# A change to a kernel

A Trainium2 kernel in Tile for eight cores. Each change is traced through the code before it is run; then its result is given, and at the end why.

## The inputs

From the reference program:

~~~python
kernel_name = 'mk_xattn_seq_d2_seqx_r4_47969e'
~~~

The reference program's inputs, by name, type and shape, before any split over the cores:

~~~text
x: bfloat16 [8, 256, 320]
ctx_768: bfloat16 [8, 77, 192]
L0_xattn_Wq: bfloat16 [320, 320]
L0_xattn_Wk: bfloat16 [192, 320]
L0_xattn_Wv: bfloat16 [192, 320]
L0_xattn_Wq_ca: bfloat16 [4, 320]
L0_xattn_Wk_ca: bfloat16 [192, 320]
L0_xattn_Wv_ca: bfloat16 [192, 320]
L0_xattn_Wout: bfloat16 [320, 320]
L0_xattn_b_out: bfloat16 [320]
L1_xattn_Wq: bfloat16 [320, 320]
L1_xattn_Wk: bfloat16 [192, 320]
L1_xattn_Wv: bfloat16 [192, 320]
L1_xattn_Wo: bfloat16 [320, 320]
L1_xattn_bo: bfloat16 [320]
~~~

## The kernel

This version passes the check below. Parts that the changes do not touch are left out, as marked.

~~~python
import math
import ml_dtypes
import numpy as np
from concourse import masks, mybir
from concourse.engine_type import EngineType
from concourse.libnrt import PhysicalAddress, get_dma_mask_from_physical, logical_to_physical_core_id
BF = mybir.dt.bfloat16
F32 = mybir.dt.float32
U32 = mybir.dt.uint32
AF = mybir.ActivationFunctionType
OP = mybir.AluOpType
AX = mybir.AxisListType
N0, N1, N2 = 10, 2, 2
# ... lines 14 to 16 left out
C_M8, C_SEL, C_MROW, C_S4, C_RS, C_W = 0, 24, 29, 30, 34, 290
def _consts():
    c = np.zeros((128, C_W), np.float32)
    p = np.arange(128)
    for k in range(3):
        for h in range(8):
            c[:, C_M8 + 8 * k + h] = ((128 * k + p) // 40 == h) & (128 * k + p < 320)
    for r in range(5):
        c[:, C_SEL + r] = p % 32 == r
    c[:, C_MROW] = p % 32 == 8
    for g in range(4):
        c[32 * g + 4, C_S4 + g] = 1.0
    for j in range(2):
        for g in range(4):
            for t in range(4):
                c[73 + t, C_RS + 128 * j + 32 * g + 4 * j + t] = 1.0
    idx = np.linspace(0, 191, 256).astype(np.int64)
    e = np.zeros((128, 2, 256), np.float32)
    for q in range(256):
        e[idx[q] % 128, idx[q] // 128, q] = 1.0
    return c.astype(ml_dtypes.bfloat16), e.astype(ml_dtypes.bfloat16)
def kernel(tc, ins, outs):
    nc = tc.nc
    out = outs[0]
    PE, ACT, DVE, POOL, SP = nc.tensor, nc.scalar, nc.vector, nc.gpsimd, nc.sync
    cnp, enp = _consts()
    cdram = nc.inline_tensor(cnp, name="kconst")
    edram = nc.inline_tensor(enp, name="kexpand")
    R40 = 1.0 / math.sqrt(40.0)
    with tc.sbuf_pool(name="sb", bufs=1) as sb, \
            tc.psum_pool(name="pM", bufs=5) as pM, \
            tc.psum_pool(name="pA", bufs=2) as pA, \
            tc.psum_pool(name="pT", bufs=1) as pT:
        def S(shape, name, dt=BF):
            return sb.tile(shape, dt, name=name)
        def tM(name, shape):
            return pM.tile(shape, F32, name=name, tag="M")
        def tA(name, shape):
            return pA.tile(shape, F32, name=name, tag="A")
        def tT(name, shape):
            return pT.tile(shape, BF, name=name, tag="T")
        xq = S([128, 2, 384], "xq")
        ctxn = S([77, 192], "ctxn")
        cst = S([128, C_W], "cst")
        idt = S([128, 128], "idt")
        ex = S([128, 2, 256], "ex")
        wqca = S([4, 384], "wqca")
        wq, wout = S([128, 3, 384], "wq"), S([128, 3, 384], "wout")
        wq1, wo1 = S([128, 3, 320], "wq1"), S([128, 3, 320], "wo1")
        wk, wv = S([96, 2, 320], "wk"), S([96, 2, 320], "wv")
        wk1, wv1 = S([96, 2, 320], "wk1"), S([96, 2, 320], "wv1")
        wkca, wvca = S([96, 2, 384], "wkca"), S([96, 2, 384], "wvca")
        w2 = S([33, 384], "w2")
        bo33 = S([33, 320], "bo33")
        warm = S([128, 256], "warm")
        DVE.memset(warm[:], 0.0)
        DVE.memset(xq[:, :, 320:384], 0.0)
        masks.make_identity(nc, idt[:])
        SP.dma_start(out=xq[:, :, 0:320], in_=ins["x"][0].rearrange("(t p) d -> p t d", p=128))
        ACT.dma_start(out=cst[:], in_=cdram[:, :])
        ACT.dma_start(out=ctxn[:], in_=ins["ctx_768"][0])
        SP.dma_start(out=wqca[:, 0:320], in_=ins["L0_xattn_Wq_ca"][:, :])
        ACT.preload_act_table_set("exp_and_others")
        def ld320(eng, t, name):
            eng.dma_start(out=t[:, 0:2, 0:320], in_=ins[name][0:256, :].rearrange("(c p) d -> p c d", p=128))
            eng.dma_start(out=t[0:64, 2, 0:320], in_=ins[name][256:320, :])
        def ld192(eng, t, name):
            eng.dma_start(out=t[:, :, 0:320], in_=ins[name].rearrange("(c p) d -> p c d", p=96))
        ld320(SP, wq, "L0_xattn_Wq")
        ld192(SP, wk, "L0_xattn_Wk")
        ld192(SP, wkca, "L0_xattn_Wk_ca")
        ld192(SP, wv, "L0_xattn_Wv")
        ld320(SP, wout, "L0_xattn_Wout")
        ld192(SP, wvca, "L0_xattn_Wv_ca")
        SP.dma_start(out=w2[32:33, 0:320], in_=ins["L0_xattn_b_out"][:].unsqueeze(0))
        SP.dma_start(out=ex[:], in_=edram[:, :, :])
        ld192(SP, wk1, "L1_xattn_Wk")
        ld320(SP, wq1, "L1_xattn_Wq")
        ld192(SP, wv1, "L1_xattn_Wv")
        ld320(SP, wo1, "L1_xattn_Wo")
        SP.dma_start(out=bo33[32:33, :], in_=ins["L1_xattn_bo"][:].unsqueeze(0))
# ... lines 98 to 122 stand in the diff
        m1pad = S([128, 2, 128], "m1pad")
# ... lines 124 to 303 stand in the diff
            DVE.tensor_tensor(out=tm[:], in0=po[:, :, 0:32], in1=rz[:].unsqueeze(2).to_broadcast([n, 8, 32]), op=OP.mult)
            s2 = S([n, 32], f"s2{s}", F32)
            DVE.tensor_reduce(out=s2[:], in_=tm[:].rearrange("p h j -> p j h"), axis=AX.X, op=OP.add)
            m2 = S([n, 8], f"m2{s}", F32)
# ... lines 308 to 461 stand in the diff
                for arm in tc.SwitchCoreId([EngineType.Pool], n=128):
                    r = arm.logical % 8
                    base = arm.logical - r
                    if r == 0:
                        tot = 0
                        for s in range(1, 8):
                            src = logical_to_physical_core_id(base + s, arm.node_id_4)
                            tot += bin(get_dma_mask_from_physical(src, int(arm))).count("1")
                        if t == 0:
                            cc.wait_entry_barrier(synchronizes=[])
                        cc.wait_inc(recv, tot, acquire=[every[:, t]])
                    else:
                        dst_ = logical_to_physical_core_id(base, arm.node_id_4)
                        pa = PhysicalAddress.from_phys(dst_, node_id=arm.node_id_4)
                        cc.remote_dma(every[:, t, r - 1, :], fin[:, t, :], remote_sem=recv, pid=pa.pnc, routing_id=arm.pa.rid,
                                      dma_engine_mask=get_dma_mask_from_physical(int(arm), dst_))
        for t in range(2):
            SP.dma_start(out=od[t, :, 0, :], in_=fin[:, t, :])
            SP.dma_start(out=od[t, :, 1:8, :], in_=every[:, t])
~~~

## The check

Each version is built for the chip and then run in the instruction-level simulator with its race detector on. The run must end, and the outputs must be finite and agree with the reference within bounds. A version can fail by a data race, a semaphore race, a deadlock, NaN or inf, wrong values, a read of memory that it has not written, or a refusal by the build. The simulator fills memory that was never written with NaN and refuses most reads of bytes that still belong to an earlier tile. Tile gives a tile its slot at its first write; tiles of one tag take their slots in the order in which the code first writes them, while other ready work may be reordered; a deadlock over slots is found when the kernel is built. The race detector takes semaphore waits and drains, with what follows from them, as order. Queue order serves between TensorE's matmuls and transposes, except in the row-tile case below; on another engine it does not order a compute instruction's write after an earlier compute instruction's read, whatever the distance. It also counts as data races, when nothing orders them, two engines on one PSUM bank and 32-partition quadrant, reads included; two matmuls from different row tiles of one tiling mode into one bank and quadrant; and two Pool instructions in which different Q7 cores both read or both write the same 16 partitions, the cores being counted from each operand's start partition. A wait on an engine's compute instruction covers its earlier compute instructions. Most reads of SBUF or PSUM bytes last written under another tensor's name are refused, padding included.

## Change 1, to the kernel above

~~~diff
--- before.py
+++ after.py
@@ -98,25 +98,13 @@
         def zero(eng, ap):
             eng.memset(ap.bitcast(U32), 0)
         wqcablk = S([128, 3, 128], "wqcablk")
-        zero(DVE, wqcablk[:])
-        DVE.memset(wqca[:, 320:384], 0.0)
         mpad = S([128, 3, 128], "mpad")
-        zero(DVE, mpad[:])
         wqp = S([128, 3, 8, 64], "wqp")
-        zero(POOL, wq[64:128, 2, :])
-        zero(POOL, wq[:, :, 320:384])
-        zero(DVE, wqp[:])
         wkp = S([96, 2, 8, 64], "wkp")
-        zero(DVE, wkp[:])
-        POOL.memset(wkca[:, :, 320:384], 0.0)
         m0pad = S([128, 2, 128], "m0pad")
-        zero(POOL, m0pad[:])
         v0x = S([73, 8, 41], "v0x")
-        POOL.memset(v0x[:], 1.0)
         g2blk = S([128, 3, 8, 32], "g2blk")
-        zero(POOL, g2blk[:])
         xg = S([128, 2, 8, 33], "xg")
-        POOL.memset(xg[:, :, :, 32:33], 1.0)
         wk1p = S([96, 2, 20, 32], "wk1p")
         wq1p = S([128, 3, 20, 32], "wq1p")
         v1x = S([77, 20, 17], "v1x")
@@ -124,180 +112,193 @@
         hsn = S([128, 2, 384], "hsn")
         on = S([128, 2, 384], "on")
         p2t = S([33, 256], "p2t")
+        k1m = S([128, 4, 77], "k1m")
+        every = S([128, 2, 7, 320], "every")
         xt = S([128, 3, 256], "xt")
         u = S([128, 256], "u")
         ca1a = S([128, 2, 192], "ca1a")
         ctxt = S([96, 2, 77], "ctxt")
         wqt = S([128, 3, 320], "wqt")
-        pw = tM("pwarm", [128, 256])
+        g2s = S([128, 3, 32], "g2s")
+        k0p = S([128, 4, 73], "k0p")
+        k1p = S([128, 5, 77], "k1p")
+        q0t = S([128, 2, 4, 128], "q0t")
+        ca2A, ca2B = S([128, 2, 128], "ca2A"), S([128, 2, 64], "ca2B")
+        ecA, ecB = S([128, 4, 2, 2, 128], "ecA"), S([128, 4, 2, 2, 64], "ecB")
+        mt0, mt1 = S([128, 2, 128], "mt0"), S([128, 2, 128], "mt1")
+        e0 = S([73, 2, 2, 4, 128], "e0")
+        hst = S([128, 3, 2, 128], "hst")
+        x1t = S([128, 3, 2, 128], "x1t")
+        q1t = S([128, 2, 5, 128], "q1t")
+        e1 = S([77, 2, 4, 5, 128], "e1")
+        ot = S([128, 3, 2, 128], "ot")
+        fin = S([128, 2, 320], "fin")
+        T = {}
+        zero(DVE, wqcablk[:])
+        DVE.memset(wqca[:, 320:384], 0.0)
+        zero(DVE, mpad[:])
+        zero(DVE, wqp[:])
+        zero(DVE, wkp[:])
+        zero(POOL, wq[64:128, 2, :])
+        zero(POOL, wq[:, :, 320:384])
+        POOL.memset(wkca[:, :, 320:384], 0.0)
+        zero(POOL, g2blk[:])
+        zero(POOL, m0pad[:])
+        POOL.memset(v0x[:], 1.0)
+        POOL.memset(xg[:, :, :, 32:33], 1.0)
         def busy(n, src):
             for _ in range(n):
                 PE.matmul(pw[:], lhsT=src, rhs=warm[:], start=True, stop=True)
-        with tc.manual_schedule(engines={EngineType.PE}):
-            busy(N0, warm[:, 0:128])
-            pt = tT("ptx", [128, 2, 3, 128])
-            for t in range(2):
-                for c in range(3):
-                    PE.transpose(pt[:, t, c, :], xq[:, t, 128 * c:128 * c + 128], idt[:])
-            for t in range(2):
-                DVE.tensor_copy(out=xt[:, :, 128 * t:128 * t + 128], in_=pt[:, t])
-            pwc = tA("pwqca", [128, 3, 4])
-            for c in range(3):
-                PE.matmul(pwc[:, c, :], lhsT=wqca[:, 128 * c:128 * c + 128], rhs=idt[0:4, 0:4], start=True, stop=True)
-            pr = tA("pca", [128, 2, 192])
-            for j in range(2):
-                PE.matmul(pr[:, j, :], lhsT=cst[0:77, C_RS + 128 * j:C_RS + 128 * j + 128], rhs=ctxn[:], start=True, stop=True)
-            ACT.copy(out=ca1a[:], in_=pr[:])
+        def U_blk():
             for c in range(3):
                 DVE.tensor_tensor(
                     out=wqcablk[:, c, :].rearrange("p (g w) -> p g w", g=4)[:, :, 0:8].rearrange("p g (j t) -> p g j t", j=2),
-                    in0=pwc[:, c, :].unsqueeze(1).unsqueeze(1).to_broadcast([128, 4, 2, 4]),
+                    in0=T["pwc"][:, c, :].unsqueeze(1).unsqueeze(1).to_broadcast([128, 4, 2, 4]),
                     in1=cst[:, C_M8 + 8 * c:C_M8 + 8 * c + 8].rearrange("p (g j) -> p g j", j=2).unsqueeze(3).to_broadcast([128, 4, 2, 4]),
                     op=OP.mult)
-            busy(N1, xq[:, 0, 0:128])
-            pu = tA("pu", [128, 256])
-            for c in range(3):
-                PE.matmul(pu[:], lhsT=wqcablk[:, c, :], rhs=xt[:, c, :], start=c == 0, stop=c == 2)
-            DVE.tensor_scalar(out=u[:], in0=pu[:], scalar1=R40, scalar2=cst[:, C_MROW:C_MROW + 1], op0=OP.mult, op1=OP.add)
-            pc = tA("pctx", [96, 2, 77])
-            for k in range(2):
-                PE.matmul(pc[:, k, :], lhsT=ctxn[:, 96 * k:96 * k + 96], rhs=idt[0:77, 0:77], start=True, stop=True)
-            ACT.copy(out=wqp[:, :, :, 0:40], in_=wq[:, :, 0:320].rearrange("p c (h d) -> p c h d", h=8))
-            ACT.copy(out=ctxt[:], in_=pc[:])
-            busy(N2, xq[:, 0, 0:128])
-            ptw = tT("ptw", [128, 3, 320])
-            for co in range(3):
-                for ci in range(3):
-                    n = 128 if ci < 2 else 64
-                    PE.transpose(ptw[:, co, 128 * ci:128 * ci + n], wq[0:n, ci, 128 * co:128 * co + 128], idt[0:n, 0:n])
-            ACT.copy(out=wqt[:], in_=ptw[:])
-        tl = [tM("pc1", [128, 2, 256]) for _ in range(4)]
-        for j in range(2):
-            for g in range(4):
-                PE.matmul(tl[g][:, j, :], lhsT=ca1a[32 * g:32 * g + 32, j, 0:128], rhs=u[32 * g:32 * g + 32, :],
-                          start=True, stop=True, tile_position=(32 * g, 0))
-        for g in range(4):
-            DVE.tensor_reduce(out=mpad[:, 0:2, 32 * g + 8], in_=tl[g][:], axis=AX.X, op=OP.max, negate=True)
-        tl = [tM("pc1b", [128, 256]) for _ in range(4)]
-        for j in range(2):
-            for g in range(4):
-                PE.matmul(tl[g][64 * j:64 * j + 64, :], lhsT=ca1a[32 * g:32 * g + 32, j, 128:192], rhs=u[32 * g:32 * g + 32, :],
+        def ptw(co):
+            if co == 0:
+                T["ptw"] = tT("ptw", [128, 3, 320])
+            for ci in range(3):
+                n = 128 if ci < 2 else 64
+                PE.transpose(T["ptw"][:, co, 128 * ci:128 * ci + n], wq[0:n, ci, 128 * co:128 * co + 128], idt[0:n, 0:n])
+        def pc1():
+            T["pc1"] = [tM("pc1", [128, 2, 256]) for _ in range(4)]
+            for j in range(2):
+                for g in range(4):
+                    PE.matmul(T["pc1"][g][:, j, :], lhsT=ca1a[32 * g:32 * g + 32, j, 0:128], rhs=u[32 * g:32 * g + 32, :],
+                              start=True, stop=True, tile_position=(32 * g, 0))
+        def redA(g):
+            DVE.tensor_reduce(out=mpad[:, 0:2, 32 * g + 8], in_=T["pc1"][g][:], axis=AX.X, op=OP.max, negate=True)
+        def pc1b(g):
+            T["pc1b", g] = tM("pc1b", [128, 256])
+            for j in range(2):
+                PE.matmul(T["pc1b", g][64 * j:64 * j + 64, :], lhsT=ca1a[32 * g:32 * g + 32, j, 128:192], rhs=u[32 * g:32 * g + 32, :],
                           start=True, stop=True, tile_position=(32 * g, 64 * j))
-        for g in range(4):
-            DVE.tensor_reduce(out=mpad[:, 2, 32 * g + 8:32 * g + 9], in_=tl[g][:], axis=AX.X, op=OP.max, negate=True)
-        POOL.tensor_copy(out=wkp[:, :, :, 0:40], in_=wk[:].rearrange("p c (h d) -> p c h d", h=8))
-        def headmask(name, w):
-            pk = tA("p" + name, [128, 3, 4])
+        def redB(g):
+            DVE.tensor_reduce(out=mpad[:, 2, 32 * g + 8:32 * g + 9], in_=T["pc1b", g][:], axis=AX.X, op=OP.max, negate=True)
+        def pca2(s):
+            n, c0 = (128, 0) if s == 0 else (64, 128)
+            pr2 = T["pca2", s] = tA("pca2", [128, 2, n])
+            for j in range(2):
+                PE.matmul(pr2[:, j, :], lhsT=cst[0:77, C_RS + 128 * j:C_RS + 128 * j + 128], rhs=ctxn[:, c0:c0 + n], start=j == 0, stop=False)
+            for j in range(2):
+                PE.matmul(pr2[:, j, :], lhsT=mpad[:, j if s == 0 else 2, :],
+                          rhs=idt[:] if s == 0 else idt[:, 64 * j:64 * j + 64], start=False, stop=j == 1)
+        def pc2(s, gs):
+            n, ca = (128, ca2A) if s == 0 else (64, ca2B)
+            for g in gs:
+                T["pc2", s, g] = tM("pc2", [128, 2, 2 * n])
+            for kt in range(2):
+                for g in gs:
+                    PE.matmul(T["pc2", s, g][:, kt, :], lhsT=u[32 * g:32 * g + 32, 128 * kt:128 * kt + 128],
+                              rhs=ca[32 * g:32 * g + 32, :, :], start=True, stop=True, tile_position=(32 * g, 0))
+        def exp2(s, g):
+            ec = ecA if s == 0 else ecB
+            ACT.activation(out=ec[:, g].rearrange("p k j c -> p k (j c)"), in_=T["pc2", s, g][:], func=AF.Exp)
+        def head4(name, w):
+            pk = T[name] = tA("p" + name, [128, 3, 4])
             for c in range(3):
                 for k in range(2):
                     PE.matmul(pk[:, c, :], lhsT=w[:, k, 128 * c:128 * c + 128], rhs=ctxt[:, k, 73:77], start=k == 0, stop=k == 1)
+        def headblk(name):
             o = S([128, 3, 32], name)
             sk = S([128, 3, 4], "s" + name)
-            ACT.copy(out=sk[:], in_=pk[:])
+            ACT.copy(out=sk[:], in_=T[name][:])
             POOL.tensor_tensor(
                 out=o[:].rearrange("p c (h t) -> p c h t", h=8),
                 in0=sk[:].unsqueeze(2).to_broadcast([128, 3, 8, 4]),
                 in1=cst[:, C_M8:C_M8 + 24].rearrange("p (c h) -> p c h", h=8).unsqueeze(3).to_broadcast([128, 3, 8, 4]),
                 op=OP.mult)
             return o
-        q0t = S([128, 2, 4, 128], "q0t")
-        def q0(t):
-            pq = tA("pq0", [128, 4, 128])
+        def pk0():
+            T["pk0"] = tA("pk0", [128, 4, 73])
             for c in range(4):
+                for k in range(2):
+                    PE.matmul(T["pk0"][:, c, :], lhsT=wkp[:, k, 2 * c:2 * c + 2, :], rhs=ctxt[:, k, 0:73], start=k == 0, stop=k == 1)
+        def pq0(t, cs):
+            if cs[0] == 0:
+                T["pq0", t] = tA("pq0", [128, 4, 128])
+            for c in cs:
                 for k in range(3):
-                    PE.matmul(pq[:, c, :], lhsT=wqp[:, k, 2 * c:2 * c + 2, :], rhs=xt[:, k, 128 * t:128 * t + 128], start=k == 0, stop=k == 2)
-            ACT.copy(out=q0t[:, t], in_=pq[:])
-        k2blk = headmask("k2blk", wkca)
-        q0(0)
-        pk0 = tA("pk0", [128, 4, 73])
-        for c in range(4):
+                    PE.matmul(T["pq0", t][:, c, :], lhsT=wqp[:, k, 2 * c:2 * c + 2, :], rhs=xt[:, k, 128 * t:128 * t + 128], start=k == 0, stop=k == 2)
+        def pg2(k2blk):
+            pg = T["pg"] = tA("pg2", [128, 3, 32])
+            for ci in range(3):
+                n = 128 if ci < 2 else 64
+                for co in range(3):
+                    PE.matmul(pg[0:n, ci, :], lhsT=wqt[:, co, 128 * ci:128 * ci + n], rhs=k2blk[:, co, :], start=co == 0, stop=co == 2)
+        def g2():
+            pg = T["pg"]
+            ACT.mul(out=g2s[:, 0:2], in_=pg[:, 0:2, :], mul=R40)
+            ACT.mul(out=g2s[0:64, 2], in_=pg[0:64, 2, :], mul=R40)
+            for c, (h0, n) in enumerate(((0, 4), (3, 4), (6, 2))):
+                r = 128 if c < 2 else 64
+                POOL.tensor_tensor(
+                    out=g2blk[0:r, c, h0:h0 + n, :],
+                    in0=g2s[0:r, c, :].unsqueeze(1).to_broadcast([r, n, 32]),
+                    in1=cst[0:r, C_M8 + 8 * c + h0:C_M8 + 8 * c + h0 + n].unsqueeze(2).to_broadcast([r, n, 32]),
+                    op=OP.mult)
+        def pxg(kt):
+            T["pxg", kt] = tA("pxg", [128, 8, 32])
+            for c in range(3):
+                PE.matmul(T["pxg", kt][:], lhsT=xt[:, c, 128 * kt:128 * kt + 128], rhs=g2blk[:, c], start=c == 0, stop=c == 2)
+        def pv0():
+            T["pv0"] = tA("pv0", [73, 320])
             for k in range(2):
-                PE.matmul(pk0[:, c, :], lhsT=wkp[:, k, 2 * c:2 * c + 2, :], rhs=ctxt[:, k, 0:73], start=k == 0, stop=k == 1)
-        k0p = S([128, 4, 73], "k0p")
-        ACT.mul(out=k0p[:], in_=pk0[:], mul=R40)
-        pg = tA("pg2", [128, 3, 32])
-        for ci in range(3):
-            for co in range(3):
-                n = 128 if ci < 2 else 64
-                PE.matmul(pg[0:n, ci, :], lhsT=wqt[:, co, 128 * ci:128 * ci + n], rhs=k2blk[:, co, :], start=co == 0, stop=co == 2)
-        g2s = S([128, 3, 32], "g2s")
-        ACT.mul(out=g2s[:, 0:2], in_=pg[:, 0:2, :], mul=R40)
-        ACT.mul(out=g2s[0:64, 2], in_=pg[0:64, 2, :], mul=R40)
-        for c, (h0, n) in enumerate(((0, 4), (3, 4), (6, 2))):
-            r = 128 if c < 2 else 64
-            POOL.tensor_tensor(
-                out=g2blk[0:r, c, h0:h0 + n, :],
-                in0=g2s[0:r, c, :].unsqueeze(1).to_broadcast([r, n, 32]),
-                in1=cst[0:r, C_M8 + 8 * c + h0:C_M8 + 8 * c + h0 + n].unsqueeze(2).to_broadcast([r, n, 32]),
-                op=OP.mult)
-        q0(1)
-        def ca2nd(name, sl, n, c0):
-            pr2 = tA(name, [128, 2, n])
-            for j in range(2):
-                PE.matmul(pr2[:, j, :], lhsT=cst[0:77, C_RS + 128 * j:C_RS + 128 * j + 128], rhs=ctxn[:, c0:c0 + n], start=j == 0, stop=False)
-            for j in range(2):
-                PE.matmul(pr2[:, j, :], lhsT=mpad[:, j if sl == 0 else 2, :],
-                          rhs=idt[:] if sl == 0 else idt[:, 64 * j:64 * j + 64], start=False, stop=j == 1)
-            o = S([128, 2, n], name + "s")
-            ACT.copy(out=o[:], in_=pr2[:])
-            return o
-        def ca_exp(name, ca, n, ec):
-            tl = [tM(name, [128, 2, 2 * n]) for _ in range(4)]
-            for kt in range(2):
-                for g in range(4):
-                    PE.matmul(tl[g][:, kt, :], lhsT=u[32 * g:32 * g + 32, 128 * kt:128 * kt + 128],
-                              rhs=ca[32 * g:32 * g + 32, :, :], start=True, stop=True, tile_position=(32 * g, 0))
-            for g in range(4):
-                ACT.activation(out=ec[:, g].rearrange("p k j c -> p k (j c)"), in_=tl[g][:], func=AF.Exp)
-        ecA = S([128, 4, 2, 2, 128], "ecA")
-        ecB = S([128, 4, 2, 2, 64], "ecB")
-        ca_exp("pc2", ca2nd("pca2A", 0, 128, 0), 128, ecA)
-        mt0 = S([128, 2, 128], "mt0")
-        def l0max(t):
-            ps = [tM("ps0", [128, 4, 73]) for _ in range(2)]
+                PE.matmul(T["pv0"][:], lhsT=ctxt[:, k, 0:73], rhs=wv[:, k, :], start=k == 0, stop=k == 1)
+        def ps0(t):
+            T["ps0", t] = [tM("ps0", [128, 4, 73]) for _ in range(2)]
             for c in range(4):
                 for j in range(2):
-                    PE.matmul(ps[j][:, c, :], lhsT=q0t[64 * j:64 * j + 64, t, c, :], rhs=k0p[64 * j:64 * j + 64, c, :],
+                    PE.matmul(T["ps0", t][j][:, c, :], lhsT=q0t[64 * j:64 * j + 64, t, c, :], rhs=k0p[64 * j:64 * j + 64, c, :],
                               start=True, stop=True, tile_position=(64 * j, 0))
+        def red0(t, j):
+            DVE.tensor_reduce(out=m0pad[:, t, 32 * j:32 * j + 4], in_=T["ps0", t][j][:], axis=AX.X, op=OP.max, negate=True)
+        def mT(pad, t):
+            T["mt"] = tT("ptm", [128, 128])
+            PE.transpose(T["mt"][:], pad[:, t, :], idt[:])
+        def mTc(dst, t):
+            DVE.tensor_copy(out=dst[:, t, :], in_=T["mt"][:])
+        def pe0(t):
+            ps = T["pe0", t] = [tM("pe0", [73, 4, 128]) for _ in range(2)]
+            for c in range(4):
+                for j in range(2):
+                    PE.matmul(ps[j][:, c, :], lhsT=k0p[64 * j:64 * j + 64, c, :], rhs=q0t[64 * j:64 * j + 64, t, c, :],
+                              start=c == 0, stop=False, tile_position=(64 * j, 0))
+        def pe0m(t):
+            ps = T["pe0", t]
+            for c in range(4):
+                for j in range(2):
+                    PE.matmul(ps[j][:, c, :], lhsT=cst[32 * j:32 * j + 32, C_SEL + c:C_SEL + c + 1].to_broadcast([32, 73]),
+                              rhs=mt0[32 * j:32 * j + 32, t, :], start=False, stop=c == 3, tile_position=(32 * j, 0))
+        def exp0(t, j):
+            ACT.activation(out=e0[:, t, j], in_=T["pe0", t][j][:], func=AF.Exp)
+        def po0(t):
+            po = T["po0", t] = tA("po0", [128, 8, 41])
             for j in range(2):
-                DVE.tensor_reduce(out=m0pad[:, t, 32 * j:32 * j + 4], in_=ps[j][:], axis=AX.X, op=OP.max, negate=True)
-            ptm = tT("ptm0", [128, 128])
-            PE.transpose(ptm[:], m0pad[:, t, :], idt[:])
-            DVE.tensor_copy(out=mt0[:, t, :], in_=ptm[:])
-        l0max(0)
-        for kt in range(2):
-            px = tA("pxg", [128, 8, 32])
-            for c in range(3):
-                PE.matmul(px[:], lhsT=xt[:, c, 128 * kt:128 * kt + 128], rhs=g2blk[:, c], start=c == 0, stop=c == 2)
-            ACT.copy(out=xg[:, kt, :, 0:32], in_=px[:])
-        ca_exp("pc2b", ca2nd("pca2B", 1, 64, 128), 64, ecB)
-        l0max(1)
-        pv0 = tA("pv0", [73, 320])
-        for k in range(2):
-            PE.matmul(pv0[:], lhsT=ctxt[:, k, 0:73], rhs=wv[:, k, :], start=k == 0, stop=k == 1)
-        ACT.copy(out=v0x[:, :, 0:40], in_=pv0[:].rearrange("p (h d) -> p h d", h=8))
-        POOL.memset(wvca[:, :, 320:384], 0.0)
-        zero(POOL, wout[64:128, 2, :])
-        POOL.memset(wout[:, :, 320:384], 0.0)
-        POOL.memset(w2[32:33, 320:384], 0.0)
-        POOL.memset(hsn[:, :, 320:384], 0.0)
-        POOL.memset(p2t[32:33, :], 1.0)
-        zero(POOL, wk1p[:])
-        POOL.tensor_copy(out=wk1p[:, :, :, 0:16], in_=wk1[:].rearrange("p c (h d) -> p c h d", h=20))
-        zero(POOL, wq1p[:])
-        POOL.tensor_copy(out=wq1p[:, 0:2, :, 0:16], in_=wq1[:, 0:2, :].rearrange("p c (h d) -> p c h d", h=20))
-        POOL.tensor_copy(out=wq1p[0:64, 2, :, 0:16], in_=wq1[0:64, 2, :].rearrange("p (h d) -> p h d", h=20))
-        POOL.memset(v1x[:], 1.0)
-        zero(POOL, m1pad[:])
-        POOL.memset(bo33[0:32, :], 0.0)
-        zero(POOL, wo1[64:128, 2, :])
-        POOL.memset(on[:, :, 320:384], 0.0)
-        every = S([128, 2, 7, 320], "every")
-        def ca2(s, ec, n):
-            po = tA("poz", [n, 8, 33])
+                for c in range(4):
+                    PE.matmul(po[:, 2 * c + j, :], lhsT=e0[:, t, j, c, :], rhs=v0x[:, 2 * c + j, :], start=True, stop=True)
+        def nrm0(t):
+            r0 = S([128, 8], f"r0_{t}", F32)
+            DVE.reciprocal(r0[:], T["po0", t][:, :, 40])
+            DVE.tensor_tensor(out=hsn[:, t, 0:320].rearrange("p (h d) -> p h d", h=8), in0=T["po0", t][:, :, 0:40],
+                              in1=r0[:].unsqueeze(2).to_broadcast([128, 8, 40]), op=OP.mult)
+        def pth(t):
+            T["pth"] = tT("pth", [128, 3, 128])
+            for c in range(3):
+                PE.transpose(T["pth"][:, c, :], hsn[:, t, 128 * c:128 * c + 128], idt[:])
+        def hstc(t):
+            DVE.tensor_copy(out=hst[:, :, t, :], in_=T["pth"][:])
+        def poz(s):
+            ec, n = (ecA, 128) if s == 0 else (ecB, 64)
+            T["poz", s] = tA("poz", [n, 8, 33])
             for h in range(8):
                 for kt in range(2):
-                    PE.matmul(po[:, h, :], lhsT=ec[:, h // 2, kt, h % 2, :], rhs=xg[:, kt, h, :], start=kt == 0, stop=kt == 1)
+                    PE.matmul(T["poz", s][:, h, :], lhsT=ec[:, h // 2, kt, h % 2, :], rhs=xg[:, kt, h, :], start=kt == 0, stop=kt == 1)
+        def sm_a(s):
+            n = 128 if s == 0 else 64
+            po = T["poz", s]
             rz = S([n, 8], f"rz{s}", F32)
             DVE.reciprocal(rz[:], po[:, :, 32])
             tm = S([n, 8, 32], f"tm{s}", F32)
@@ -308,154 +309,317 @@
             s2v = s2[:].rearrange("p (h t) -> p h t", t=4)
             DVE.tensor_reduce(out=m2[:], in_=s2v, axis=AX.X, op=OP.max)
             DVE.tensor_tensor(out=s2v, in0=s2v, in1=m2[:].unsqueeze(2).to_broadcast([n, 8, 4]), op=OP.subtract)
-            e2 = S([n, 8, 4], f"e2{s}", F32)
-            ACT.activation(out=e2[:], in_=s2v, func=AF.Exp)
+            T["e2", s] = S([n, 8, 4], f"e2{s}", F32)
+            T["s2v", s] = s2v
+        def sm_e(s):
+            ACT.activation(out=T["e2", s][:], in_=T["s2v", s], func=AF.Exp)
+        def sm_b(s):
+            n = 128 if s == 0 else 64
             d2 = S([n, 8], f"d2{s}", F32)
+            e2 = T["e2", s]
             DVE.tensor_reduce(out=d2[:], in_=e2[:], axis=AX.X, op=OP.add)
             DVE.reciprocal(d2[:], d2[:])
-            pp = S([n, 32], f"p2{s}")
+            pp = T["p2", s] = S([n, 32], f"p2{s}")
             DVE.tensor_tensor(out=pp[:].rearrange("p (h t) -> p h t", t=4), in0=e2[:],
                               in1=d2[:].unsqueeze(2).to_broadcast([n, 8, 4]), op=OP.mult)
-            return pp
-        e0 = S([73, 2, 2, 4, 128], "e0")
-        hst = S([128, 3, 2, 128], "hst")
-        def l0exp(t):
-            ps = [tM("pe0", [73, 4, 128]) for _ in range(2)]
-            for c in range(4):
-                for j in range(2):
-                    PE.matmul(ps[j][:, c, :], lhsT=k0p[64 * j:64 * j + 64, c, :], rhs=q0t[64 * j:64 * j + 64, t, c, :],
-                              start=c == 0, stop=False, tile_position=(64 * j, 0))
-            for c in range(4):
-                for j in range(2):
-                    PE.matmul(ps[j][:, c, :], lhsT=cst[32 * j:32 * j + 32, C_SEL + c:C_SEL + c + 1].to_broadcast([32, 73]),
-                              rhs=mt0[32 * j:32 * j + 32, t, :], start=False, stop=c == 3, tile_position=(32 * j, 0))
-            for j in range(2):
-                ACT.activation(out=e0[:, t, j], in_=ps[j][:], func=AF.Exp)
-        def l0pv(t):
-            po = tA("po0", [128, 8, 41])
-            for h in range(8):
-                PE.matmul(po[:, h, :], lhsT=e0[:, t, h % 2, h // 2, :], rhs=v0x[:, h, :], start=True, stop=True)
-            r0 = S([128, 8], f"r0_{t}", F32)
-            DVE.reciprocal(r0[:], po[:, :, 40])
-            DVE.tensor_tensor(out=hsn[:, t, 0:320].rearrange("p (h d) -> p h d", h=8), in0=po[:, :, 0:40],
-                              in1=r0[:].unsqueeze(2).to_broadcast([128, 8, 40]), op=OP.mult)
-            pth = tT("pth", [128, 3, 128])
-            for c in range(3):
-                PE.transpose(pth[:, c, :], hsn[:, t, 128 * c:128 * c + 128], idt[:])
-            DVE.tensor_copy(out=hst[:, :, t, :], in_=pth[:])
-        l0exp(0)
-        p2 = [ca2(0, ecA, 128)]
-        l0exp(1)
-        l0pv(0)
-        p2.append(ca2(1, ecB, 64))
-        v2blk = headmask("v2blk", wvca)
-        pw2 = tA("pw2", [32, 384])
-        for c in range(3):
-            PE.matmul(pw2[:], lhsT=v2blk[:, c, :], rhs=wout[:, c, :], start=c == 0, stop=c == 2)
-        ACT.copy(out=w2[0:32, :], in_=pw2[:])
-        l0pv(1)
-        pk1 = tA("pk1", [128, 5, 77])
-        for g in range(5):
+        def pw2(v2blk):
+            T["pw2"] = tA("pw2", [32, 384])
+            for c in range(3):
+                PE.matmul(T["pw2"][:], lhsT=v2blk[:, c, :], rhs=wout[:, c, :], start=c == 0, stop=c == 2)
+        def pk1():
+            T["pk1"] = tA("pk1", [128, 5, 77])
+            for g in range(5):
+                for k in range(2):
+                    PE.matmul(T["pk1"][:, g, :], lhsT=wk1p[:, k, 4 * g:4 * g + 4, :], rhs=ctxt[:, k, :], start=k == 0, stop=k == 1)
+        def pv1():
+            T["pv1"] = tA("pv1", [77, 320])
             for k in range(2):
-                PE.matmul(pk1[:, g, :], lhsT=wk1p[:, k, 4 * g:4 * g + 4, :], rhs=ctxt[:, k, :], start=k == 0, stop=k == 1)
-        k1p = S([128, 5, 77], "k1p")
-        ACT.mul(out=k1p[:], in_=pk1[:], mul=0.25)
-        k1m = S([128, 4, 77], "k1m")
-        POOL.memset(k1m[:], 0.0)
-        for g in range(4):
-            POOL.tensor_copy(out=k1m[32 * g:32 * g + 32, g, :], in_=k1p[32 * g:32 * g + 32, 4, :])
-        pv1 = tA("pv1", [77, 320])
-        for k in range(2):
-            PE.matmul(pv1[:], lhsT=ctxt[:, k, :], rhs=wv1[:, k, :], start=k == 0, stop=k == 1)
-        ACT.copy(out=v1x[:, :, 0:16], in_=pv1[:].rearrange("p (h d) -> p h d", h=20))
-        x1t = S([128, 3, 2, 128], "x1t")
-        q1t = S([128, 2, 5, 128], "q1t")
-        mt1 = S([128, 2, 128], "mt1")
-        e1 = S([77, 2, 4, 5, 128], "e1")
-        ot = S([128, 3, 2, 128], "ot")
-        fin = S([128, 2, 320], "fin")
-        def l1q(t):
-            pp2 = tA("pp2", [32, 128])
-            PE.matmul(pp2[:], lhsT=p2[0][:], rhs=ex[:, 0, 128 * t:128 * t + 128], start=True, stop=t == 0)
+                PE.matmul(T["pv1"][:], lhsT=ctxt[:, k, :], rhs=wv1[:, k, :], start=k == 0, stop=k == 1)
+        def pp2(t):
+            p = T["pp2"] = tA("pp2", [32, 128])
+            PE.matmul(p[:], lhsT=T["p2", 0][:], rhs=ex[:, 0, 128 * t:128 * t + 128], start=True, stop=t == 0)
             if t == 1:
-                PE.matmul(pp2[:], lhsT=p2[1][:], rhs=ex[0:64, 1, 128:256], start=False, stop=True)
-            ACT.copy(out=p2t[0:32, 128 * t:128 * t + 128], in_=pp2[:])
-            px = tA("px1", [128, 3, 128])
+                PE.matmul(p[:], lhsT=T["p2", 1][:], rhs=ex[0:64, 1, 128:256], start=False, stop=True)
+        def p2c(t):
+            ACT.copy(out=p2t[0:32, 128 * t:128 * t + 128], in_=T["pp2"][:])
+        def px1(t):
+            px = T["px1", t] = tA("px1", [128, 3, 128])
             for c in range(3):
                 PE.matmul(px[:, c, :], lhsT=idt[:], rhs=xt[:, c, 128 * t:128 * t + 128], start=c == 0, stop=False)
+            for c in range(3):
                 for k in range(3):
                     PE.matmul(px[:, c, :], lhsT=wout[:, k, 128 * c:128 * c + 128], rhs=hst[:, k, t, :], start=False, stop=False)
-            for c in range(3):
-                PE.matmul(px[:, c, :], lhsT=w2[:, 128 * c:128 * c + 128], rhs=p2t[:, 128 * t:128 * t + 128], start=False, stop=c == 2)
-            ACT.copy(out=x1t[:, :, t, :], in_=px[:])
-            pq = [tA("pq1", [128, 3, 128]) for _ in range(2)]
+        def px1w(t):
+            for c in range(3):
+                PE.matmul(T["px1", t][:, c, :], lhsT=w2[:, 128 * c:128 * c + 128], rhs=p2t[:, 128 * t:128 * t + 128], start=False, stop=c == 2)
+        def x1c(t):
+            ACT.copy(out=x1t[:, :, t, :], in_=T["px1", t][:])
+        def pq1(t):
+            pq = T["pq1", t] = [tA("pq1", [128, 3, 128]) for _ in range(2)]
             for g in range(5):
                 for k in range(3):
                     PE.matmul(pq[g // 3][:, g % 3, :], lhsT=wq1p[:, k, 4 * g:4 * g + 4, :], rhs=x1t[:, k, t, :], start=k == 0, stop=k == 2)
-            ACT.copy(out=q1t[:, t, 0:3, :], in_=pq[0][:])
-            DVE.tensor_copy(out=q1t[:, t, 3:5, :], in_=pq[1][:, 0:2, :])
-        def l1max(t):
-            tl = [tM("ps1", [128, 5, 77]) for _ in range(4)]
+        def q1c(t):
+            ACT.copy(out=q1t[:, t, 0:3, :], in_=T["pq1", t][0][:])
+            DVE.tensor_copy(out=q1t[:, t, 3:5, :], in_=T["pq1", t][1][:, 0:2, :])
+        def ps1(t, gs):
+            for g in gs:
+                T["ps1", t, g] = tM("ps1", [128, 5, 77])
             for c in range(5):
-                for g in range(4):
-                    PE.matmul(tl[g][:, c, :], lhsT=q1t[32 * g:32 * g + 32, t, c, :], rhs=k1p[32 * g:32 * g + 32, c, :],
+                for g in gs:
+                    PE.matmul(T["ps1", t, g][:, c, :], lhsT=q1t[32 * g:32 * g + 32, t, c, :], rhs=k1p[32 * g:32 * g + 32, c, :],
                               start=True, stop=True, tile_position=(32 * g, 0))
-            for g in range(4):
-                DVE.tensor_reduce(out=m1pad[:, t, 32 * g:32 * g + 5], in_=tl[g][:], axis=AX.X, op=OP.max, negate=True)
-            ptm = tT("ptm1", [128, 128])
-            PE.transpose(ptm[:], m1pad[:, t, :], idt[:])
-            DVE.tensor_copy(out=mt1[:, t, :], in_=ptm[:])
-        def l1exp(t):
-            tl = [tM("pe1", [77, 4, 128]) for _ in range(4)]
+        def red1(t, g):
+            DVE.tensor_reduce(out=m1pad[:, t, 32 * g:32 * g + 5], in_=T["ps1", t, g][:], axis=AX.X, op=OP.max, negate=True)
+        def pe1(t, g):
+            tl = T["pe1", t, g] = tM("pe1", [77, 4, 128])
             for c in range(4):
-                for g in range(4):
-                    PE.matmul(tl[g][:, c, :], lhsT=k1p[32 * g:32 * g + 32, c, :], rhs=q1t[32 * g:32 * g + 32, t, c, :],
-                              start=c == 0, stop=False, tile_position=(32 * g, 0))
+                PE.matmul(tl[:, c, :], lhsT=k1p[32 * g:32 * g + 32, c, :], rhs=q1t[32 * g:32 * g + 32, t, c, :],
+                          start=c == 0, stop=False, tile_position=(32 * g, 0))
             for c in range(4):
-                for g in range(4):
-                    PE.matmul(tl[g][:, c, :], lhsT=cst[32 * g:32 * g + 32, C_SEL + c:C_SEL + c + 1].to_broadcast([32, 77]),
-                              rhs=mt1[32 * g:32 * g + 32, t, :], start=False, stop=c == 3, tile_position=(32 * g, 0))
-            for g in range(4):
-                ACT.activation(out=e1[:, t, g, 0:4, :], in_=tl[g][:], func=AF.Exp)
-            tz = tA("pe1z", [77, 4, 128])
+                PE.matmul(tl[:, c, :], lhsT=cst[32 * g:32 * g + 32, C_SEL + c:C_SEL + c + 1].to_broadcast([32, 77]),
+                          rhs=mt1[32 * g:32 * g + 32, t, :], start=False, stop=c == 3, tile_position=(32 * g, 0))
+        def exp1(t, g):
+            ACT.activation(out=e1[:, t, g, 0:4, :], in_=T["pe1", t, g][:], func=AF.Exp)
+        def pez(t):
+            tz = T["pez", t] = tA("pe1z", [77, 4, 128])
             for g in range(4):
                 PE.matmul(tz[:, g, :], lhsT=k1m[:, g, :], rhs=q1t[:, t, 4, :], start=g == 0, stop=False)
-            for g in range(4):
-                PE.matmul(tz[:, g, :], lhsT=cst[:, C_S4 + g:C_S4 + g + 1].to_broadcast([128, 77]), rhs=mt1[:, t, :], start=False, stop=g == 3)
-            ACT.activation(out=e1[:, t, :, 4, :], in_=tz[:], func=AF.Exp)
-        def l1out(t):
-            po = tA("po1", [128, 20, 17])
-            for g in range(4):
-                for c in range(5):
-                    h = 4 * c + g
-                    PE.matmul(po[:, h, :], lhsT=e1[:, t, g, c, :], rhs=v1x[:, h, :], start=True, stop=True)
-            r1 = S([128, 20], f"r1_{t}", F32)
-            DVE.reciprocal(r1[:], po[:, :, 16])
-            DVE.tensor_tensor(out=on[:, t, 0:320].rearrange("p (h d) -> p h d", h=20), in0=po[:, :, 0:16],
-                              in1=r1[:].unsqueeze(2).to_broadcast([128, 20, 16]), op=OP.mult)
-            pto = tT("pto", [128, 3, 128])
-            for c in range(3):
-                PE.transpose(pto[:, c, :], on[:, t, 128 * c:128 * c + 128], idt[:])
-            DVE.tensor_copy(out=ot[:, :, t, :], in_=pto[:])
-            pf = tA("pf", [128, 320])
-            PE.matmul(pf[:], lhsT=p2t[:, 128 * t:128 * t + 128], rhs=bo33[:], start=True, stop=False)
+        def pezm(t):
+            for g in range(4):
+                PE.matmul(T["pez", t][:, g, :], lhsT=cst[:, C_S4 + g:C_S4 + g + 1].to_broadcast([128, 77]), rhs=mt1[:, t, :], start=False, stop=g == 3)
+        def expz(t):
+            ACT.activation(out=e1[:, t, :, 4, :], in_=T["pez", t][:], func=AF.Exp)
+        def po1(t, gs):
+            if gs[0] == 0:
+                T["po1", t] = tA("po1", [128, 16, 17])
+            for g in gs:
+                for c in range(4):
+                    PE.matmul(T["po1", t][:, 4 * c + g, :], lhsT=e1[:, t, g, c, :], rhs=v1x[:, 4 * c + g, :], start=True, stop=True)
+        def po1z(t):
+            T["po1z", t] = tA("po1z", [128, 4, 17])
+            for g in range(4):
+                PE.matmul(T["po1z", t][:, g, :], lhsT=e1[:, t, g, 4, :], rhs=v1x[:, 16 + g, :], start=True, stop=True)
+        def nrm1(t):
+            r1 = S([128, 16], f"r1_{t}", F32)
+            DVE.reciprocal(r1[:], T["po1", t][:, :, 16])
+            DVE.tensor_tensor(out=on[:, t, 0:256].rearrange("p (h d) -> p h d", h=16), in0=T["po1", t][:, :, 0:16],
+                              in1=r1[:].unsqueeze(2).to_broadcast([128, 16, 16]), op=OP.mult)
+        def nrm1z(t):
+            r1 = S([128, 4], f"r1z_{t}", F32)
+            DVE.reciprocal(r1[:], T["po1z", t][:, :, 16])
+            DVE.tensor_tensor(out=on[:, t, 256:320].rearrange("p (h d) -> p h d", h=4), in0=T["po1z", t][:, :, 0:16],
+                              in1=r1[:].unsqueeze(2).to_broadcast([128, 4, 16]), op=OP.mult)
+        def pto(t):
+            T["pto", t] = tT("pto", [128, 2, 128])
+            for c in range(2):
+                PE.transpose(T["pto", t][:, c, :], on[:, t, 128 * c:128 * c + 128], idt[:])
+            DVE.tensor_copy(out=ot[:, 0:2, t, :], in_=T["pto", t][:])
+        def ptoz(t):
+            T["ptoz", t] = tT("ptoz", [128, 128])
+            PE.transpose(T["ptoz", t][:], on[:, t, 256:384], idt[:])
+            DVE.tensor_copy(out=ot[:, 2, t, :], in_=T["ptoz", t][:])
+        def pf(t):
+            p = T["pf", t] = tA("pf", [128, 320])
+            PE.matmul(p[:], lhsT=p2t[:, 128 * t:128 * t + 128], rhs=bo33[:], start=True, stop=False)
             for c in range(3):
                 n = 128 if c < 2 else 64
-                PE.matmul(pf[:, 128 * c:128 * c + n], lhsT=x1t[:, c, t, :], rhs=idt[:, 0:n], start=False, stop=False)
-            for k in range(3):
-                PE.matmul(pf[:], lhsT=ot[:, k, t, :], rhs=wo1[:, k, :], start=False, stop=k == 2)
-            DVE.tensor_copy(out=fin[:, t, :], in_=pf[:])
-        l1q(0)
-        l1max(0)
-        l1q(1)
-        l1max(1)
-        l1exp(0)
-        l1out(0)
-        l1exp(1)
-        l1out(1)
+                PE.matmul(p[:, 128 * c:128 * c + n], lhsT=x1t[:, c, t, :], rhs=idt[:, 0:n], start=False, stop=False)
+        def pfo(t, ks):
+            for k in ks:
+                PE.matmul(T["pf", t][:], lhsT=ot[:, k, t, :], rhs=wo1[:, k, :], start=False, stop=k == 2)
+        def finc(t):
+            ACT.copy(out=fin[:, t, 0:160], in_=T["pf", t][:, 0:160])
+            DVE.tensor_copy(out=fin[:, t, 160:320], in_=T["pf", t][:, 160:320])
+        with tc.manual_schedule(engines={EngineType.PE, EngineType.Activation, EngineType.DVE, EngineType.Pool}):
+            pw = tM("pwarm", [128, 256])
+            busy(N0, warm[:, 0:128])
+            pt = tT("ptx", [128, 2, 3, 128])
+            for t in range(2):
+                for c in range(3):
+                    PE.transpose(pt[:, t, c, :], xq[:, t, 128 * c:128 * c + 128], idt[:])
+            for t in range(2):
+                DVE.tensor_copy(out=xt[:, :, 128 * t:128 * t + 128], in_=pt[:, t])
+            T["pwc"] = tA("pwqca", [128, 3, 4])
+            for c in range(3):
+                PE.matmul(T["pwc"][:, c, :], lhsT=wqca[:, 128 * c:128 * c + 128], rhs=idt[0:4, 0:4], start=True, stop=True)
+            pr = tA("pca", [128, 2, 192])
+            for j in range(2):
+                PE.matmul(pr[:, j, :], lhsT=cst[0:77, C_RS + 128 * j:C_RS + 128 * j + 128], rhs=ctxn[:], start=True, stop=True)
+            U_blk()
+            ACT.copy(out=ca1a[:], in_=pr[:])
+            busy(N1, xq[:, 0, 0:128])
+            pu = tA("pu", [128, 256])
+            for c in range(3):
+                PE.matmul(pu[:], lhsT=wqcablk[:, c, :], rhs=xt[:, c, :], start=c == 0, stop=c == 2)
+            DVE.tensor_scalar(out=u[:], in0=pu[:], scalar1=R40, scalar2=cst[:, C_MROW:C_MROW + 1], op0=OP.mult, op1=OP.add)
+            pc = tA("pctx", [96, 2, 77])
+            for k in range(2):
+                PE.matmul(pc[:, k, :], lhsT=ctxn[:, 96 * k:96 * k + 96], rhs=idt[0:77, 0:77], start=True, stop=True)
+            ACT.copy(out=ctxt[:], in_=pc[:])
+            ACT.copy(out=wqp[:, :, :, 0:40], in_=wq[:, :, 0:320].rearrange("p c (h d) -> p c h d", h=8))
+            POOL.tensor_copy(out=wkp[:, :, :, 0:40], in_=wk[:].rearrange("p c (h d) -> p c h d", h=8))
+            ptw(0)
+            ptw(1)
+            pc1()
+            for g in range(4):
+                redA(g)
+            ptw(2)
+            ACT.copy(out=wqt[:], in_=T["ptw"][:])
+            head4("k2blk", wkca)
+            k2blk = headblk("k2blk")
+            pc1b(0)
+            pq0(0, range(4))
+            ACT.copy(out=q0t[:, 0], in_=T["pq0", 0][:])
+            pc1b(1)
+            pk0()
+            ACT.mul(out=k0p[:], in_=T["pk0"][:], mul=R40)
+            pc1b(2)
+            pg2(k2blk)
+            g2()
+            pc1b(3)
+            for g in range(4):
+                redB(g)
+            pv0()
+            ACT.copy(out=v0x[:, :, 0:40], in_=T["pv0"][:].rearrange("p (h d) -> p h d", h=8))
+            pca2(0)
+            ACT.copy(out=ca2A[:], in_=T["pca2", 0][:])
+            pq0(1, range(4))
+            DVE.tensor_copy(out=q0t[:, 1], in_=T["pq0", 1][:])
+            pc2(0, (0, 1))
+            exp2(0, 0)
+            exp2(0, 1)
+            pc2(0, (2, 3))
+            pca2(1)
+            ACT.copy(out=ca2B[:], in_=T["pca2", 1][:])
+            exp2(0, 2)
+            exp2(0, 3)
+            ps0(0)
+            red0(0, 0)
+            red0(0, 1)
+            for kt in range(2):
+                pxg(kt)
+                DVE.tensor_copy(out=xg[:, kt, :, 0:32], in_=T["pxg", kt][:])
+            pc2(1, (0, 1))
+            pc2(1, (2, 3))
+            for g in range(4):
+                exp2(1, g)
+            mT(m0pad, 0)
+            mTc(mt0, 0)
+            ps0(1)
+            red0(1, 0)
+            red0(1, 1)
+            poz(0)
+            pe0(0)
+            pe0m(0)
+            exp0(0, 0)
+            exp0(0, 1)
+            sm_a(0)
+            mT(m0pad, 1)
+            mTc(mt0, 1)
+            poz(1)
+            pe0(1)
+            pe0m(1)
+            sm_e(0)
+            exp0(1, 0)
+            exp0(1, 1)
+            sm_b(0)
+            po0(0)
+            nrm0(0)
+            sm_a(1)
+            sm_e(1)
+            pth(0)
+            hstc(0)
+            POOL.memset(wvca[:, :, 320:384], 0.0)
+            zero(POOL, wout[64:128, 2, :])
+            POOL.memset(wout[:, :, 320:384], 0.0)
+            POOL.memset(w2[32:33, 320:384], 0.0)
+            POOL.memset(hsn[:, :, 320:384], 0.0)
+            zero(POOL, wk1p[:])
+            POOL.tensor_copy(out=wk1p[:, :, :, 0:16], in_=wk1[:].rearrange("p c (h d) -> p c h d", h=20))
+            zero(POOL, wq1p[:])
+            POOL.tensor_copy(out=wq1p[:, 0:2, :, 0:16], in_=wq1[:, 0:2, :].rearrange("p c (h d) -> p c h d", h=20))
+            POOL.tensor_copy(out=wq1p[0:64, 2, :, 0:16], in_=wq1[0:64, 2, :].rearrange("p (h d) -> p h d", h=20))
+            POOL.memset(p2t[32:33, :], 1.0)
+            POOL.memset(v1x[:], 1.0)
+            zero(POOL, m1pad[:])
+            POOL.memset(bo33[0:32, :], 0.0)
+            zero(POOL, wo1[64:128, 2, :])
+            POOL.memset(on[:, :, 320:384], 0.0)
+            POOL.memset(k1m[:], 0.0)
+            head4("v2blk", wvca)
+            v2blk = headblk("v2blk")
+            pk1()
+            ACT.mul(out=k1p[:], in_=T["pk1"][:], mul=0.25)
+            for g in range(4):
+                POOL.tensor_copy(out=k1m[32 * g:32 * g + 32, g, :], in_=k1p[32 * g:32 * g + 32, 4, :])
+            for t in range(2):
+                zero(POOL, every[:, t])
+            pw2(v2blk)
+            ACT.copy(out=w2[0:32, :], in_=T["pw2"][:])
+            po0(1)
+            nrm0(1)
+            pp2(0)
+            p2c(0)
+            px1(0)
+            px1w(0)
+            x1c(0)
+            pth(1)
+            hstc(1)
+            sm_b(1)
+            pq1(0)
+            q1c(0)
+            pv1()
+            ACT.copy(out=v1x[:, :, 0:16], in_=T["pv1"][:].rearrange("p (h d) -> p h d", h=20))
+            ps1(0, range(4))
+            for g in range(4):
+                red1(0, g)
+            pp2(1)
+            p2c(1)
+            px1(1)
+            px1w(1)
+            x1c(1)
+            mT(m1pad, 0)
+            mTc(mt1, 0)
+            pq1(1)
+            q1c(1)
+            for g in range(4):
+                ps1(1, (g,))
+                red1(1, g)
+            pez(0)
+            pezm(0)
+            for g in range(4):
+                pe1(0, g)
+                exp1(0, g)
+            expz(0)
+            mT(m1pad, 1)
+            mTc(mt1, 1)
+            pez(1)
+            pezm(1)
+            po1(0, range(4))
+            nrm1(0)
+            for g in range(4):
+                pe1(1, g)
+                exp1(1, g)
+            expz(1)
+            po1z(0)
+            nrm1z(0)
+            pto(0)
+            pf(0)
+            ptoz(0)
+            pfo(0, range(3))
+            finc(0)
+            po1(1, range(4))
+            nrm1(1)
+            pto(1)
+            po1z(1)
+            nrm1z(1)
+            pf(1)
+            pfo(1, range(2))
+            ptoz(1)
+            pfo(1, (2,))
+            finc(1)
         od = out.rearrange("r (t p) d -> t p r d", p=128)
-        for t in range(2):
-            POOL.memset(every[:, t].bitcast(U32), 0)
         with tc.collective(replica_groups=[list(range(8))], shared_outs=[every[:]], sems=2) as cc:
             for t in range(2):
                 recv = cc.sems[t]
~~~

### Trace

1. Hunks, in order.
- Hunk 1: the early memsets leave their places beside their tiles (`wqcablk`, `mpad`, `wqp`, `wkp`, `m0pad`, `v0x`, `g2blk`, `xg`, pads of `wq`, `wqca`, `wkca`).
- Hunk 2, first part: tiles are declared together (`k1m`, `every`, `hst`, `e0`, `e1`, ...); those memsets are re-issued; the phases become small functions passing tiles through the dict `T`.
- Hunk 2 and 3, functions: tags M (5 slots), A (2), T (1) are kept. `po1` is split into [128,16,17] and [128,4,17], `pto` into two chunks plus `ptoz`, `finc` into ACT and DVE halves.
- Hunk 3, main list: `tc.manual_schedule` now covers PE, Activation, DVE and Pool; all phases are called in a new interleaving. The late Pool memsets (`hsn`, `wout`, `w2`, `p2t`, `m1pad`, `on`, `every`, ...) sit after `hstc(0)`.

2. Slots of tag A: can a first write wait for a reader that stands later in the list? The sequence is pwqca, pca, pu, pctx, pk2blk, pq0(0), pk0, pg2, pv0, pca2(0), pq0(1), pca2(1), pxg, pxg, poz(0), poz(1), po0(0), pv2blk, pk1, pw2, po0(1), pp2(0), px1(0), pq1 twice, pv1, pp2(1), px1(1), pq1 twice, pez(0), pez(1), po1(0), po1z(0), pf(0), po1(1), po1z(1), pf(1). Each needs one free slot of the two; it is enough that the tile two places before it and all earlier ones are released.
- Through pxg every copy follows its matmuls at once or within one phase; `U_blk()` and the `ca1a` copy come before `pu`.
- po0(0) needs poz(0): `sm_a(0)` precedes it. For pv2blk the release of poz(1) is enough: `sm_a(1)` precedes it.
- po1(0) needs pez(0): `expz(0)` comes first. For po1z(0) the release of pez(1) is enough: `expz(1)` stands just before it.
- pf(0) needs po1(0): `nrm1(0)` is earlier. po1z(1) needs pf(0): `finc(0)` is earlier. pf(1) needs po1(1): `nrm1(1)` is earlier.
No cycle on tag A.

3. Slots of tag M, five places. pwarm is 1, pc1 2-5, pc1b 6-9, pc2(0) 10-13, ps0(0) 14-15, pc2(1) 16-19, ps0(1) 20-21, pe0(0) 22-23, pe0(1) 24-25, ps1(0) 26-29, then ps1(1) and pe1.
- pc1b(0) reuses pwarm, whose last `busy(N1, ...)` is past.
- 10 needs 5 (`redA(3)`, earlier); 11 needs 6 (`redB(0)`, earlier); 15 needs 10 (`exp2(0, 0)`, earlier).
- 19 needs 14 (`red0(0, 0)`, earlier); 21 needs 16 (`exp2(1, 0)`, earlier); 25 needs 20 (`red0(1, 0)`, earlier).
- In the last phase each `ps1(1, (g,))` and `pe1` is followed by its reader.
Tag T has one slot: `ptw(0)` to `ptw(2)` fill one tile with no other T tile between, and every other T tile is copied before the next is written. No slot cycle appears.

4. Are the row-tiled matmuls still one bank per row tile? `pc1`, `pc2`, `ps1` and `pe1` keep one tile per g; `ps0` and `pe0` one per j. The Trainium skill's PSUM page asks that different row tiles not meet in one bank; separate live tiles satisfy that. In `pe0` the selector matmuls of j=1 sit at row 32 while the k0p ones sit at row 64, both into `ps[1]`. These are two tiling modes, and the counted conflict concerns row tiles of one mode. No fault found there.

5. Accumulation flags. `px1` clears the bank's bits at c=0 only, then later columns overwrite clear bits, and all remaining matmuls add. The loop is merely split in two. `pf` starts with the full-width bias matmul, and `pfo(1, range(2))` then `pfo(1, (2,))` gives the same adds. `po1` uses start=True per slice with no later accumulation, which is harmless by the skill's note on clearing bits but not data. `T["po1", t][:, 4 * c + g, :]` covers 16 heads and po1z heads 16 to 19; `on` columns 0:256 and 256:320 match. These close.

6. Early memsets against their readers. `zero(DVE, mpad[:])` precedes `redA`; `zero(POOL, m0pad[:])` precedes `red0`; `v0x` ones precede the copy into columns 0:40; `xg` column 32 precedes `poz`; `wkca` and `wq` pads precede `head4` and `ptw`. All are written first in the list.

7. Late memsets against their readers, one by one, from the block after `hstc(0)`.
- `wvca` pad: first read `head4("v2blk", wvca)`, after it. `wout` pad and rows 64:128: first read `pw2`, after. `w2` row 32 pad: first read `px1w(0)`, after.
- `wk1p`, `wq1p`, `v1x`, `m1pad`, `bo33`, `wo1`, `on`, `k1m`, `p2t` row 32: the first reads `pk1`, `pq1(0)`, `po1`, `mT(m1pad, 0)`, `pf`, `pfo`, `pto`/`ptoz`, `pez`, `px1w` all come after.
- `hsn[:, :, 320:384]`: readers are `pth(0)` and `pth(1)`. `pth` runs `PE.transpose(T["pth"][:, c, :], hsn[:, t, 128 * c:128 * c + 128], idt[:])` for c = 0, 1, 2; at c=2 it reads columns 256 to 383.

8. Is `hsn` 320:384 for t=0 written before `pth(0)`? The list runs `po0(0)`, `nrm0(0)`, `sm_a(1)`, `sm_e(1)`, `pth(0)`, `hstc(0)`, and only then `POOL.memset(wvca...)`, ..., `POOL.memset(hsn[:, :, 320:384], 0.0)`. `nrm0(0)` writes `hsn[:, t, 0:320]` only. No early line in hunk 2 touches `hsn`, and the old memset near `l0max(1)` is a removed line. The tile has its own name with bufs=1, so nobody else fills those bytes.
Dependencies follow the traced order, so the memset is a write after the transpose's read; it is made to wait for the transpose, never the other way. On every schedule the transpose reads 64 columns on 128 partitions that were never written.

9. Would the values be harmless otherwise? The unwritten columns land in `T["pth"][64:128, 2, :]` and, by `hstc(0)`, in `hst[64:128, 2, 0, :]`. In `px1(0)` they meet the zero rows of `wout[64:128, 2, :]`. NaN times zero is NaN, so the sum over all partitions would be spoiled, reaching x1t and the output. The case t=1 is fine, since `pth(1)` follows the memset.

10. Remaining places. `every` is zeroed on Pool before the collective under its own name. `finc` splits one PSUM tile between ACT and DVE: both read one bank and quadrant, and by the Tile rule same-bank accesses of two engines in one tensor are serialised. New operands are legal: ACT and DVE read PSUM, and Pool touches only SBUF.

11. Weighing: no slot cycle, no bank race and no refused operand was found. The certain fault is the transpose in `pth(0)` of `hsn[:, 0, 320:384]` ahead of its memset. It is first met as a read of never-written memory; its NaN in `px1(0)` is the consequence. The forecast is a failure by unwritten read, with NaN as the nearest alternative label.

Verdict before the run: it reads memory that it has not written, or goes out of bounds (chance of passing: 3 in 100).

### Result

The version produced NaN or inf.

~~~text
concourse.bass_interp.WorkerFailure: Worker process crashed during simulation: 1 (exit code 1), 2 (exit code 1), 3 (exit code 1), 4 (exit code 1), 5 (exit code 1), 6 (exit code 1), 7 (exit code 1), 8 (exit code 1)
Worker 1 raised bass_rust.NonfiniteError: pth_558 has 8192 nan elements, 16.666666666666664%
(The other workers' errors are in this exception's `raised`, and on stderr.)
~~~

## Trying a fix

Step 8 found this fault. The message's `pth_558` is the transpose tile of `pth(0)`: 8192 NaN elements are the 128 × 64 unwritten elements of `hsn[:, 0, 320:384]`, one sixth of 128 × 384. Their memset must precede `pth(0)`; beside the early memsets it covers both halves.

~~~diff
--- before.py
+++ after.py
@@ -147,4 +147,5 @@
         POOL.memset(v0x[:], 1.0)
         POOL.memset(xg[:, :, :, 32:33], 1.0)
+        POOL.memset(hsn[:, :, 320:384], 0.0)
         def busy(n, src):
             for _ in range(n):
@@ -535,5 +536,4 @@
             POOL.memset(wout[:, :, 320:384], 0.0)
             POOL.memset(w2[32:33, 320:384], 0.0)
-            POOL.memset(hsn[:, :, 320:384], 0.0)
             zero(POOL, wk1p[:])
             POOL.tensor_copy(out=wk1p[:, :, :, 0:16], in_=wk1[:].rearrange("p c (h d) -> p c h d", h=20))
~~~

The memset now comes first in traced order, so both transposes depend on it; `nrm0` writes only columns 0:320, which are disjoint. No tile, slot or byte of space is added. The other late memsets all precede their first readers. The remaining risk is a second fault hidden by the early stop, in the second layer, in the split of `finc` or in the collective; a recount of tags A, M and T finds none. Chance of passing: 88 in 100.

The patched version passed the check.

The run confirms that the early memset of `hsn[:, :, 320:384]` ends the failure, and the check finds no second fault behind it; the patched version was not run on a chip. The patch cures the fault and keeps the rest of the change. It gives up only this memset's late place on Pool. A place inside the scheduled list before `pth(0)`, for instance after `g2()`, would also do.

## Why change 1 failed

Two rules decide. By the check's text the simulator fills memory that was never written with NaN. Tile takes its dependencies from the traced order, so a later write of the same bytes waits for an earlier read and cannot supply that read. In the original kernel the same memset stood before `l0pv(0)`, which held the transpose.

`wout[64:128, 2, :]` is zeroed before `px1(0)`, so finite leftovers would add nothing to the result; only leftover NaN or inf bits would survive, which no run shows. So on a chip the result would depend on what those unwritten bytes held.

The trace in hindsight. The cause was right, but the failure's label was not: an unwritten read was forecast and NaN was reported. Step 8 decided it.

Step 11 is false in "first met as a read of never-written memory; its NaN in `px1(0)` is the consequence": the read returned the NaN fill, and the error was raised on `pth_558` itself, before `px1(0)`. Step 9's spread through `px1(0)` is not run.

The slot counts of steps 2 and 3 recount correctly, and the kernel was built, so no slot deadlock was found. The failing result left steps 4, 5 and 10 open; the patched version, which leaves those lines as they were, passed, so the check finds no fault in them.

To carry over. When a memset of padding columns is moved in a reordered kernel, check that in traced order it precedes the first instruction that reads any of those columns, here the first tile's transpose, and not only the later ones.
